# A change to a kernel

A Trainium2 kernel in raw Bass. Each change is traced through the code before it is run; then its result is given, and at the end why.

## The inputs

From the reference program:

~~~python
kernel_name = 'mk_seq_preln_d1_jaxref_r8_59a183'
~~~

The reference program's inputs, by name, type and shape:

~~~text
L0_attn_x: float32 [8, 512, 128]
L0_attn_qkv_w: float32 [128, 16, 192]
L0_attn_qkv_b: float32 [16, 192]
L0_attn_out_w: float32 [16, 64, 128]
L0_attn_out_b: float32 [128]
L0_ffn_Wqkv: float32 [6, 128, 3072]
L0_ffn_q_scale: float32 [6, 64]
L0_ffn_k_scale: float32 [6, 64]
L0_ffn_Wo: float32 [6, 1024, 128]
L0_ffn_ln_g: float32 [6, 128]
L0_ffn_ln_b: float32 [6, 128]
L0_ffn_W1: float32 [6, 128, 682]
L0_ffn_b1: float32 [6, 682]
L0_ffn_W2: float32 [6, 341, 128]
L0_ffn_b2: float32 [6, 128]
~~~

## The kernel

This version passes the check below. Parts that the changes do not touch are left out, as marked.

~~~python
from contextlib import ExitStack
import numpy as np
import concourse.bass as bass
from concourse import mybir
ALU = mybir.AluOpType
ACT = mybir.ActivationFunctionType
AX_X = mybir.AxisListType.X
F32 = mybir.dt.float32
BF16 = mybir.dt.bfloat16
P = 128
BATCH, SEQ, E = 8, 512, 128
HEADS, D = 16, 64
INNER = HEADS * D
PAIRS = HEADS // 2
QTILES = SEQ // P
# ... lines 16 to 18 left out
HCH = -(-DIM_INNER // P)
# ... lines 20 to 22 left out
MASKED = -1e30
# ... lines 24 to 28 left out
GROUPS = HEADS // 4
STEPS = GROUPS * KTILES
QK_CHUNKS = 4
# ... lines 32 to 34 left out
A_STEPS = HEADS * QTILES
# ... lines 36 to 40 left out
V_AT = {6: (0, 2), 7: (0, 3), 8: (0, 4), 13: (1, 0), 16: (1, 1)}
# ... lines 42 to 46 left out
def rotary_constants():
# ... lines 48 to 54 left out
    scale = base_scale[None, :] ** power[:, None]
# ... lines 56 to 60 left out
def mask_constants():
    d = np.arange(P)[:, None] - np.arange(P)[None, :]
    causal = np.where(d >= 0, 0.0, MASKED).astype(np.float32)
    band = np.where((d >= 0) & (d <= WINDOW), 0.0, MASKED).astype(np.float32)
    return causal, np.tile(band, (1, 4))
N_CONST = 4 + 2 + 2 + 6 + 1 + 2 + 2 * HCH + 1
WL_DMAS = 16 * (2 + HCH)
def build(nc, T, out, depth=DEPTH):
    ITEMS = depth * BATCH
    with ExitStack() as ctx:
# ... lines 71 to 76 left out
        YB = SEQ + 1
        yT = sb("yT", [P, BATCH * YB])
        w_qkv = sb("w_qkv", [P, 2, 3 * INNER])
        w_out = sb("w_out", [P, PAIRS, E])
        w1 = sb("w1", [P, 2 * DIM_INNER])
        w2 = sb("w2", [P, HCH, E])
        qT = sb("qT", [P, PAIRS, SEQ])
        kT = sb("kT", [P, PAIRS, SEQ])
# ... lines 85 to 91 stand in the diff
        sq = sb("sq", [P, 2, 512])
        prob = sb("prob", [P, 4, 512])
        probT = sb("probT", [P, 4, 4, P])
        hidden = sb("hidden", [P, HCH, SEQ])
        start = attnT[:].rearrange("p c q -> p (c q)")
        base_c = start[:, 0:512].rearrange("p (r t d) -> p r t d", r=2, t=QTILES)
        base_s = start[:, 512:1024].rearrange("p (r t d) -> p r t d", r=2, t=QTILES)
        scale_d = start[:, 1024:1024 + 2 * DEPTH * D].rearrange("p (r c) -> p r c", r=2)
        scale_sw = start[:, 2048:2048 + 2 * DEPTH * D].rearrange("p (r c) -> p r c", r=2)
        tab_c = sb("tab_c", [P, DEPTH, 2, QTILES, D])
        tab_s = sb("tab_s", [P, DEPTH, 2, QTILES, D])
        identf = sb("identf", [P, P])
        identb = sb("identb", [P, P], BF16)
        causal = sb("causal", [P, P], BF16)
        band = sb("band", [P, 4 * P], BF16)
        mean_w = sb("mean_w", [P, P])
        eps_c = sb("eps_c", [P, 1])
        lift_c = sb("lift_c", [P, 1])
        bq = sb("bq", [P, PAIRS])
        bk = sb("bk", [P, PAIRS])
        bv = sb("bv", [P, PAIRS])
        b_out = sb("b_out", [P, 1])
        ln_gb = sb("ln_gb", [P, 2, DEPTH])
        b1 = sb("b1", [P, 2, HCH, DEPTH])
        b2 = sb("b2", [P, DEPTH])
# ... lines 117 to 122 stand in the diff
        nm = sb("nm", [P, 4 * STEPS])
        rs = sb("rs", [P, 4 * STEPS])
        ri = sb("ri", [P, 4 * STEPS])
        x_tok = probT[:, 0]
        pj = [psum(f"pj{i}") for i in range(2)]
        pt = psum("pt")
        px = psum("px")
        ps = [psum(f"ps{i}") for i in range(2)]
# ... lines 131 to 137 stand in the diff
            gate_mm gate_out a_mm gelu prod w2_mm y2 tabs
            aq_mm aq_out ak_mm ak_out av_mm av_out a_scored a_maxed a_exped a_recip a_norm a_turned
            a_pt_even a_pt_odd a_pv a_o_out a_wo y0 fin_add fin_turned fin_out stored""".split()
        S = {k: sem(k) for k in names}
        block = ctx.enter_context(nc.Block())
        def first(n):
            return isinstance(n, int) and n == 0
        def second(n):
# ... lines 146 to 151 stand in the diff
                sp.dma_start(x_tok[:], T["x"][0].rearrange("(t p) e -> p t e", p=P)).then_inc(S["x_in"], 16)
                c = S["const_in"]
                sp.dma_start(identf[:], T["ident"]).then_inc(c, 16)
                sp.dma_start(mask_f, T["masks"]).then_inc(c, 16)
                for j in range(3):
                    sp.dma_start(w_qkv[:, 0, j * INNER:(j + 1) * INNER].rearrange("e (h d) -> e h d", d=D),
                                 T["a_qkv_w"][:, :, j * D:(j + 1) * D]).then_inc(S["wa_in"], 16)
                sp.dma_start(w_out[:], T["a_out_w"].rearrange("(c two) d e -> (two d) c e", two=2)).then_inc(S["wa_in"], 16)
                qkv_b = T["a_qkv_b"].rearrange("(c two) (j d) -> j two d c", two=2, j=3)
                for j, dst in enumerate((bq, bk, bv)):
                    for two in range(2):
                        sp.dma_start(dst[two * D:(two + 1) * D, :], qkv_b[j, two]).then_inc(c, 16)
                sp.dma_start(b_out[:], T["a_out_b"].unsqueeze(1)).then_inc(c, 16)
# ... lines 165 to 167 left out
                for r, name in enumerate(("q_scale", "k_scale")):
                    flat = T[name].rearrange("l d -> (l d)").unsqueeze(0).to_broadcast([P, DEPTH * D])
# ... lines 170 to 174 left out
                        lo = ag * DIM_INNER + i * P
                        sp.dma_start(b1[0:HROWS[i], ag, i], T["b1"][:, lo:lo + HROWS[i]].rearrange("l e -> e l")).then_inc(c, 16)
                sp.dma_start(b2[:], T["b2"].rearrange("l e -> e l")).then_inc(c, 16)
                sp.dma_start(w_qkv[:, 1], T["Wqkv"][0]).then_inc(S["wq_in"], 16)
# ... lines 179 to 187 stand in the diff
                    sp.dma_start(w1[:], T["W1"][bass.ds(l, 1)].rearrange("o e c -> e (o c)")).then_inc(S["wl_in"], 16)
                    for i in range(HCH):
                        sp.dma_start(w2[0:HROWS[i], i], T["W2"][bass.ds(l, 1), i * P:i * P + HROWS[i]].rearrange("o p e -> p (o e)")).then_inc(S["wl_in"], 16)
                sp.wait_ge(S["a_wo"], BATCH)
                load_rest(0)
                if depth > 1:
                    sp.wait_ge(S["qk_mm"], 1)
                    sp.dma_start(w_qkv[:, 0], T["Wqkv"][1]).then_inc(S["wq_in"], 16)
                if depth > 2:
                    with sp.Fori(1, depth - 1) as l:
                        sp.wait_ge(S["qk_mm"], l * (BATCH * QK_PER_ITEM) + 1)
                        sp.dma_start(w_qkv[:, bass.ds(l % 2, 1)], T["Wqkv"][bass.ds(l + 1, 1)].rearrange("o e c -> e o c")).then_inc(S["wq_in"], 16)
                        sp.wait_ge(S["w2_mm"], l * BATCH)
                        load_rest(l)
# ... lines 202 to 208 stand in the diff
                    sp.wait_ge(S["fin_add"], b)
                    sp.dma_start(xs[:], T["x1"][bass.ds(b, 1)].rearrange("o e s -> e (o s)")).then_inc(S["x1_in"], 16)
                    sp.wait_ge(S["fin_out"], b)
                    sp.dma_start(out[bass.ds(b - 1, 1)].rearrange("o (t p) e -> p (o t) e", p=P), x_tok[:]).then_inc(S["stored"], 16)
                sp.wait_ge(S["fin_out"], BATCH)
                sp.dma_start(out[BATCH - 1].rearrange("(t p) e -> p t e", p=P), x_tok[:]).then_inc(S["stored"], 16)
# ... lines 215 to 302 stand in the diff
                    pe.wait_ge(S["wq_in"], 16 * (n // BATCH) + 16)
                if t == 0 and c < 2:
                    if not first(n):
                        pe.wait_ge(S["v_out"], n * V_PER_ITEM - 1 + c)
                elif t == 1:
                    pe.wait_ge(S["v_out"], n * V_PER_ITEM + 1 + c)
                else:
                    pe.wait_ge(S["rotated"], n * QK_PER_ITEM + t * QK_CHUNKS + c - 1)
                pe.matmul(pj[c % 2][:], xs[:, t * P:(t + 1) * P], w_qkv[:, bass.ds((n // BATCH + 1) % 2, 1), c * 512:(c + 1) * 512].rearrange("p o c -> p (o c)"),
                          start=True, stop=True).then_inc(S["qk_mm"], 1)
            def project_v(n, kt):
                for g in range(2):
                    if kt < 3:
                        before = {0: QK_CHUNKS, 1: QK_CHUNKS + 2, 2: 4 * QK_CHUNKS}[kt]
                        pe.wait_ge(S["rotated"], n * QK_PER_ITEM + before - 1 + g)
                    else:
                        pe.wait_ge(S["v_out"], n * V_PER_ITEM + 2 * kt - 1 + g)
                    lo = 2 * INNER + g * 512
                    pe.matmul(pj[g][:], xs[:, kt * KT_STEP:kt * KT_STEP + P], w_qkv[:, bass.ds((n // BATCH + 1) % 2, 1), lo:lo + 512].rearrange("p o c -> p (o c)"),
                              start=True, stop=True).then_inc(S["v_mm"], 1)
# ... lines 323 to 332 left out
            def score(n, i):
                kt, g = divmod(i, GROUPS)
                if g == 0 and kt < QTILES:
                    pe.wait_ge(S["tqk_out"], n * QK_PER_ITEM + (kt + 1) * QK_CHUNKS)
                if not (first(n) and i < 2):
                    pe.wait_ge(S["exped"], n * STEPS + i - 1)
                pe.matmul(ps[i % 2][:], identb[:], band[:], start=True, stop=False, skip_group_check=True)
                r0 = kt * KT_STEP
                for j in range(4):
                    c, r = PAIRS // 2 * (g // 2) + j, (g % 2) * D
                    m = pe.matmul(ps[i % 2][:, j * P:(j + 1) * P], qT[r:r + D, c, r0:r0 + P], kT[r:r + D, c, r0:r0 + P],
                                  start=False, stop=True, skip_group_check=True)
                m.then_inc(S["scored"], 1)
            def turn(n, i):
                pe.wait_ge(S["pnorm"], n * STEPS + i + 1)
                if not (first(n) and i == 0):
                    pe.wait_ge(S["pt_out"], n * STEPS + i)
                for j in range(4):
                    m = pe.transpose(pt[:, j * P:(j + 1) * P], prob[:, i % 4, j * P:(j + 1) * P], identf[:])
                m.then_inc(S["pturned"], 1)
            def weigh(n, i):
                late = 1 - i % 2
                n, k = at(n, i - late)
                kt, g = divmod(k, GROUPS)
                if not late:
                    pe.wait_ge(S["pt_out"], n * STEPS + k + 1)
                    if g == 1:
                        pe.wait_ge(S["v_out"], n * V_PER_ITEM + 2 * kt + 2)
                    if not (first(n) and k == 1):
                        pe.wait_ge(S["o_out"], n * O_PER_ITEM + k // 2)
                c0 = 0 if kt == 0 else WINDOW
                for j in range(2 * late, 2 * late + 2):
                    for r in range(2):
                        h = 2 * (PAIRS // 2 * (g // 2) + j) + r
                        m = pe.matmul(pa[r * D:(r + 1) * D, j * P + c0:(j + 1) * P],
                                      V[:, kt, h * D:(h + 1) * D], probT[:, (k - 1 + r) % 4, j, c0:P],
                                      start=True, stop=True, skip_group_check=True)
                if late:
                    m.then_inc(S["pv_done"], 1)
            def project_out(n, c):
                if c == 0:
                    pe.wait_ge(S["wl_in"], (n // BATCH + 1) * WL_DMAS)
# ... lines 375 to 381 left out
            def ffn_gate(n, i):
                if i == 0:
                    pe.wait_ge(S["ln_done"], n + BATCH + 1)
# ... lines 385 to 387 left out
                pe.matmul(pf[0:HROWS[i], :], w1[:, lo:lo + HROWS[i]], xn[:], start=True, stop=True).then_inc(S["gate_mm"], 1)
            def ffn_up(n, i):
# ... lines 390 to 393 left out
                pe.matmul(pf[0:HROWS[i], :], w1[:, i * P:i * P + HROWS[i]], xn[:], start=True, stop=True).then_inc(S["a_mm"], 1)
            def ffn_down(n, i):
                if i == 0:
                    pe.wait_ge(S["prod"], n * HCH + HCH)
                m = pe.matmul(pf[:], w2[0:HROWS[i], i], hidden[0:HROWS[i], i], start=(i == 0), stop=(i == HCH - 1))
                if i == HCH - 1:
                    m.then_inc(S["w2_mm"], 1)
            def ffn_share(n, i, half):
                k = 2 * i + half
# ... lines 403 to 408 stand in the diff
                if k in (21, 23, 25):
                    ffn_gate(n - 1, k // 2 - 10)
                if k in (27, 30, 32):
# ... lines 412 to 414 left out
            def item(n, before=True, after=True):
                def is_on(table, i):
                    return i in table and (after or not table[i][0])
                for i in range(STEPS):
# ... lines 419 to 426 left out
                    if is_on(V_AT, i) and both:
                        o, kt = V_AT[i]
# ... lines 429 to 438 left out
                    if is_on(V_AT, i) and not both:
                        o, kt = V_AT[i]
# ... lines 441 to 463 left out
            weigh(last, STEPS - 2)
            weigh(last, STEPS - 1)
            weigh(ITEMS, 0)
# ... lines 467 to 469 left out
            with pe.Fori(1, BATCH + 1) as b:
                pe.wait_ge(S["fin_add"], b)
                for t in range(QTILES):
                    m = pe.transpose(px[:, t * P:(t + 1) * P], xin[:, t * P:(t + 1) * P], identf[:])
# ... lines 474 to 489 stand in the diff
            dve.tensor_copy(causal[:], mask_f[:, 0:P])
            dve.tensor_scalar(bq[:], bq[:], 1.0 / 8.0, None, ALU.mult)
            for r in range(2):
                v = scale_d[:, r].rearrange("p (l s j) -> p l s j", s=2, j=D // 2)
                dve.tensor_copy(scale_sw[:, r].rearrange("p (l s j) -> p l s j", s=2, j=D // 2), v[:, :, ::-1, :])
            dve.tensor_copy(band[:], mask_f[:, P:5 * P]).then_inc(S["consts"], 1)
            dve.wait_ge(S["consts"], 1)
            for l in range(depth):
                for r in range(2):
                    sd = scale_d[:, r, l * D:(l + 1) * D].unsqueeze(1).to_broadcast([P, QTILES, D])
                    ss = scale_sw[:, r, l * D:(l + 1) * D].unsqueeze(1).to_broadcast([P, QTILES, D])
# ... lines 501 to 541 stand in the diff
                else:
                    dve.wait_ge(S["v_mm"], n * V_PER_ITEM)
                shifted((n % BATCH) * YB, xs, S["xs_ok"])
            def rotate(n, t, c):
# ... lines 546 to 549 left out
                dve.tensor_reduce(n2[:, t % 2, 8 * c:8 * c + 8], sq[:, c % 2].rearrange("p (h d) -> p h d", d=D),
                                  AX_X, ALU.add).then_inc(S["summed"], 1)
# ... lines 552 to 558 left out
                dve.tensor_tensor(rot_s[:, c % 2].rearrange("p (h s j) -> p h s j", s=2, j=D // 2),
                                  swapped, ts, ALU.mult).then_inc(S["rotated"], 1)
# ... lines 561 to 563 left out
            def normalise(n, t):
# ... lines 565 to 567 left out
                dve.tensor_tensor(v, v, rn[:, t % 2, 0:HEADS].unsqueeze(2).to_broadcast([P, HEADS, D]), ALU.mult).then_inc(S["q_normed"], 1)
            def row_max(n, i):
                dve.wait_ge(S["scored"], n * STEPS + i + 1)
                dve.tensor_reduce(nm[:, 4 * i:4 * i + 4], ps[i % 2][:].rearrange("p (h k) -> p h k", h=4),
                                  AX_X, ALU.max, negate=True).then_inc(S["maxed"], 1)
            def inverse_sum(n, i):
                dve.wait_ge(S["exped"], n * STEPS + i + 1)
                dve.reciprocal(ri[:, 4 * i:4 * i + 4], rs[:, 4 * i:4 * i + 4]).then_inc(S["recipd"], 1)
            def copy_turned(n, i):
                dve.wait_ge(S["pturned"], n * STEPS + i + 1)
                if not (first(n) and i < 4):
                    dve.wait_ge(S["pv_done"], n * (STEPS // 2) + i // 2 - 1)
                dve.tensor_copy(probT[:, i % 4], pt[:].rearrange("p (h q) -> p h q", h=4)).then_inc(S["pt_out"], 1)
            def y_of(n):
                return yT[:, bass.ds((n % BATCH) * YB + 1, SEQ)]
            def add_attention(n):
                dve.wait_ge(S["wo_half"], 2 * n + 2)
                dve.tensor_tensor(y_of(n), y_of(n), pf[:], ALU.add).then_inc(S["y1"], 1)
# ... lines 586 to 592 stand in the diff
                dve.wait_ge(S["ln_rstd"], n + 2 * BATCH + 1)
                dve.tensor_tensor(xn[:], xn[:], rstd[:], ALU.mult).then_inc(S["ln_scaled"], 1)
                dve.wait_ge(S["ln_scaled"], n + 1)
                dve.tensor_scalar(xn[:], xn[:], ln_gb[:, 0, bass.ds(l, 1)], ln_gb[:, 1, bass.ds(l, 1)], ALU.mult, ALU.add).then_inc(S["ln_done"], 1)
            def ffn_product(n, i):
# ... lines 598 to 600 left out
                dve.scalar_tensor_tensor(out=hidden[0:M, i], in0=pf[0:M, :], scalar=b1[0:M, 0, i, bass.ds(n // BATCH, 1)],
                                         in1=hidden[0:M, i], op0=ALU.add, op1=ALU.mult).then_inc(S["prod"], 1)
            def add_ffn(n):
                dve.wait_ge(S["w2_mm"], n + 1)
                dve.scalar_tensor_tensor(out=y_of(n), in0=pf[:], scalar=b2[:, bass.ds(n // BATCH, 1)], in1=y_of(n),
                                         op0=ALU.add, op1=ALU.add).then_inc(S["y2"], 1)
# ... lines 607 to 657 left out
            for b in range(BATCH):
                if b >= 1:
                    dve.wait_ge(S["fin_out"], b)
                dve.wait_ge(S["x1_in"], b * 16 + 16)
# ... lines 662 to 670 stand in the diff
                act.wait_ge(S["ln_log"], k + 1)
                act.activation(rstd[:], rstd[:], ACT.Exp, scale=-0.5).then_inc(S["ln_rstd"], 1)
# ... lines 673 to 714 stand in the diff
                if not (first(n) and t == 0 and c < 2):
                    act.wait_ge(S["summed"], u - 1)
                act.activation(sq[:, c % 2], pj[c % 2][:], ACT.Square).then_inc(S["squared"], 1)
            def inverse_norm(n, t):
                act.wait_ge(S["n2_ok"], n * QTILES + t + 1)
                act.activation(rn[:, t % 2], n2[:, t % 2], ACT.Ln, scale=NORM_LIFT).then_inc(S["rn_log"], 1)
                act.wait_ge(S["rn_log"], n * QTILES + t + 1)
                act.activation(rn[:, t % 2], rn[:, t % 2], ACT.Exp, scale=-0.5, bias=lift_c[:, 0:1]).then_inc(S["rn_ok"], 1)
            def copy_qk(n, t, j):
                act.wait_ge(S["tqk"], n * QK_PER_ITEM + t * QK_CHUNKS + j + 1)
                dst = (qT, kT)[j // 2]
                act.activation(dst[:, 4 * (j % 2):4 * (j % 2) + 4, t * P:(t + 1) * P],
                               px[:].rearrange("p (c q) -> p c q", c=4), ACT.Copy).then_inc(S["tqk_out"], 1)
            def copy_v(n, kt):
                for g in range(2):
                    act.wait_ge(S["v_mm"], n * V_PER_ITEM + 2 * kt + g + 1)
                    act.activation(V[:, kt, g * 512:(g + 1) * 512], pj[g][:], ACT.Copy).then_inc(S["v_out"], 1)
            def exponentials(n, i):
# ... lines 733 to 735 left out
                for j in range(4):
                    m = act.activation(prob[:, i % 4, j * P:(j + 1) * P], ps[i % 2][:, j * P:(j + 1) * P], ACT.Exp,
                                       bias=nm[:, 4 * i + j:4 * i + j + 1], accum_out=rs[:, 4 * i + j:4 * i + j + 1])
                m.then_inc(S["exped"], 1)
            def copy_out(n, i):
                act.wait_ge(S["pv_done"], n * (STEPS // 2) + i // 2 + 1)
                kt, half = i // GROUPS, (i % GROUPS) // 2
# ... lines 743 to 745 left out
                act.activation(attnT[:, 4 * half:4 * half + 4, kt * KT_STEP + c0:kt * KT_STEP + P],
                               pa[:].rearrange("p (c q) -> p c q", c=4)[:, :, c0:P], ACT.Copy).then_inc(S["o_out"], 1)
# ... lines 748 to 764 left out
            def item(n, before=True, after=True):
                def is_on(table, i):
                    return i in table and (after or not table[i][0])
                for i in range(STEPS):
# ... lines 769 to 776 left out
                    if is_on(V_AT, i) and both:
                        o, kt = V_AT[i]
# ... lines 779 to 789 left out
                    if is_on(V_AT, i) and not both:
                        o, kt = V_AT[i]
# ... lines 792 to 821 left out
        def _(pool):
            def add(n, t, c):
# ... lines 824 to 867 left out
def kernel(**inputs):
# ... lines 869 to 879 left out
    causal, band = mask_constants()
# ... lines 881 to 888 left out
~~~

## The check

Each version is built for the chip and then run in the instruction-level simulator with its race detector on. The run must end, and the outputs must be finite and agree with the reference within bounds. A version can fail by a data race, a semaphore race, a deadlock, NaN or inf, wrong values, a read of memory that it has not written, or a refusal by the build. The simulator fills memory that was never written with NaN and refuses most reads of bytes that still belong to an earlier tile. The race detector takes semaphore waits and drains, with what follows from them, as order. Queue order serves between TensorE's matmuls and transposes, except in the row-tile case below; on another engine it does not order a compute instruction's write after an earlier compute instruction's read, whatever the distance. It also counts as data races, when nothing orders them, two engines on one PSUM bank and 32-partition quadrant, reads included; two matmuls from different row tiles of one tiling mode into one bank and quadrant; and two Pool instructions in which different Q7 cores both read or both write the same 16 partitions, the cores being counted from each operand's start partition. A wait on an engine's compute instruction covers its earlier compute instructions. Most reads of SBUF or PSUM bytes last written under another tensor's name are refused, padding included.

## Change 1, to the kernel above

~~~diff
--- before.py
+++ after.py
@@ -85,7 +85,7 @@
         V = sb("V", [P, KTILES, INNER])
         attnT = sb("attnT", [P, PAIRS, SEQ])
         qkn = sb("qkn", [P, 2, 2 * INNER])
-        probT_a = qkn[:].rearrange("p a (k q) -> p a k q", q=SEQ)
+        probT_a = qkn[:].rearrange("p a (k q) -> p (a k) q", q=SEQ)
         rot_c = sb("rot_c", [P, 2, 512])
         rot_s = sb("rot_s", [P, 2, 512])
         mask_f = rot_c[:].rearrange("p a c -> p (a c)")[:, 0:5 * P]
@@ -117,6 +117,7 @@
         xs = sb("xs", [P, SEQ])
         xin = sb("xin", [P, SEQ])
         xn = sb("xn", [P, SEQ])
+        xc = hidden[:, 0]
         rstd = hidden[:, HCH - 1]
         n2 = sb("n2", [P, 2, 2 * HEADS])
         rn = sb("rn", [P, 2, 2 * HEADS])
@@ -131,7 +132,7 @@
         po = [psum(f"po{i}") for i in range(2)]
         pa, pf = po
         pturn = [pt, px]
-        names = """const_in consts wa_in wq_in wl_in x_in x_turned x1_stored x1_in zeroed
+        names = """const_in consts wa_in wq_in wl_in x_in x_turned x_copied x1_sum x_kept x1_stored x1_in zeroed
             ln_src ln_mean ln_centred ln_squared ln_var ln_log ln_rstd ln_scaled ln_done
             xs_ok qk_mm squared summed rotated added n2_ok rn_log rn_ok q_normed k_normed tqk tqk_out
             v_mm v_out scored maxed exped recipd pnorm pturned pt_out pv_done o_out wo_half y1
@@ -146,6 +147,14 @@
             return isinstance(n, int) and n == 1
         def at(n, i):
             return (n, i) if i >= 0 else (n - 1, i + STEPS)
+        def at_a(b, s):
+            return (b, s) if s >= 0 else (b - 1, s + A_STEPS)
+        def ln_first(b):
+            return 0 if first(b) else 2 * b - 1
+        def ln_second(b):
+            return 2 * BATCH - 1 if isinstance(b, int) and b == BATCH - 1 else 2 * b + 2
+        def pair_tile(s):
+            return s // (2 * QTILES), s % (2 * QTILES) // 2
         @block.sync
         def _(sp):
             with nc.allow_non_contiguous_dma(reason="small vectors, once"):
@@ -179,9 +188,9 @@
                 with sp.Fori(1, BATCH) as b:
                     sp.wait_ge(S["x_turned"], b)
                     sp.dma_start(x_tok[:], T["x"][bass.ds(b, 1)].rearrange("o (t p) e -> p (o t) e", p=P)).then_inc(S["x_in"], 16)
-                    sp.wait_ge(S["ln_src"], b * 2)
+                    sp.wait_ge(S["x1_sum"], b)
                     sp.dma_start(T["x1"][bass.ds(b - 1, 1)].rearrange("o e s -> e (o s)"), xin[:]).then_inc(S["x1_stored"], 16)
-                sp.wait_ge(S["ln_src"], BATCH * 2)
+                sp.wait_ge(S["x1_sum"], BATCH)
                 sp.dma_start(T["x1"][BATCH - 1], xin[:]).then_inc(S["x1_stored"], 16)
                 def load_rest(l):
                     sp.dma_start(w_out[:], T["Wo"][bass.ds(l, 1)].rearrange("o (c p) e -> p (o c) e", p=P)).then_inc(S["wl_in"], 16)
@@ -202,7 +211,7 @@
                 if depth > 1:
                     sp.wait_ge(S["w2_mm"], (depth - 1) * BATCH)
                     load_rest(depth - 1)
-                sp.wait_ge(S["x1_stored"], 16 * BATCH + 16)
+                sp.wait_ge(S["x1_stored"], 16 * BATCH)
                 sp.wait_ge(S["y2"], ITEMS)
                 sp.dma_start(xs[:], T["x1"][0]).then_inc(S["x1_in"], 16)
                 with sp.Fori(1, BATCH) as b:
@@ -215,88 +224,145 @@
                 sp.wait_ge(S["stored"], 16 * BATCH)
         @block.tensor
         def _(pe):
-            def mean(bank, k):
-                pe.wait_ge(S["ln_src"], k + 1)
-                pe.matmul(bank[:], mean_w[:], xin[:], start=True, stop=True).then_inc(S["ln_mean"], 1)
+            def mean(bank, k, src=xin):
+                pe.matmul(bank[:], mean_w[:], src[:], start=True, stop=True).then_inc(S["ln_mean"], 1)
             def variance(bank, k):
                 pe.wait_ge(S["ln_squared"], k + 1)
                 pe.matmul(bank[:], mean_w[:], rstd[:], start=True, stop=True).then_inc(S["ln_var"], 1)
             pe.wait_ge(S["consts"], 1)
             pe.wait_ge(S["wa_in"], 64)
             pe.wait_ge(S["zeroed"], 1)
-            with pe.Fori(0, BATCH) as b:
+            def turn_x(b):
                 pe.wait_ge(S["x_in"], b * 16 + 16)
+                if not first(b):
+                    pe.wait_ge(S["aq_out"], b * PAIRS)
                 for t in range(QTILES):
-                    m = pe.transpose(px[:, t * P:(t + 1) * P], x_tok[:, t], identf[:])
+                    m = pe.transpose(pj[0][:, t * P:(t + 1) * P], x_tok[:, t], identf[:])
                 m.then_inc(S["x_turned"], 1)
-                mean(pj[1], b * 2)
-                variance(pj[0], b * 2)
-                pe.wait_ge(S["ln_done"], b + 1)
-                def project_qk(c):
-                    if c == 1:
-                        pe.wait_ge(S["av_out"], b * (2 * QTILES) + 2 * QTILES)
-                    elif c >= 2:
-                        pe.wait_ge(S["aq_out"], b * PAIRS + c)
-                    pe.matmul(pj[0][:], w_qkv[:, 0, c * P:(c + 1) * P], xn[:], start=True, stop=True).then_inc(S["aq_mm"], 1)
-                    if c >= 2:
-                        pe.wait_ge(S["ak_out"], b * PAIRS + c)
-                    pe.matmul(pj[1][:], w_qkv[:, 0, INNER + c * P:INNER + (c + 1) * P], xn[:], start=True, stop=True).then_inc(S["ak_mm"], 1)
-                def project_v(t, g):
+            def x_mean(b):
+                if not first(b):
+                    pe.wait_ge(S["ak_out"], b * PAIRS)
+                pe.wait_ge(S["x_copied"], b + 1)
+                mean(pj[1], ln_first(b), xs)
+            def project_qk_a(b, c):
+                if c == 0:
+                    pe.wait_ge(S["ln_done"], b + 1)
+                elif c == 2 and not first(b):
+                    pe.wait_ge(S["ln_centred"], ln_second(b - 1) + 1)
+                elif c == 2:
+                    pe.wait_ge(S["av_out"], 2 * QTILES - 1)
+                else:
+                    pe.wait_ge(S["aq_out"], b * PAIRS + c)
+                pe.matmul(pj[0][:], w_qkv[:, 0, c * P:(c + 1) * P], xn[:], start=True, stop=True).then_inc(S["aq_mm"], 1)
+                if c == 2 and not first(b):
+                    pe.wait_ge(S["ln_log"], ln_second(b - 1) + 1)
+                elif c == 2:
+                    pe.wait_ge(S["av_out"], 2 * QTILES)
+                elif c > 0:
+                    pe.wait_ge(S["ak_out"], b * PAIRS + c)
+                pe.matmul(pj[1][:], w_qkv[:, 0, INNER + c * P:INNER + (c + 1) * P], xn[:], start=True, stop=True).then_inc(S["ak_mm"], 1)
+            def project_v_a(b, t):
+                for g in range(2):
                     if t == 0:
-                        pe.wait_ge(S["aq_out"] if g == 0 else S["ak_out"], b * PAIRS + 1)
+                        pe.wait_ge(S["aq_out"] if g == 0 else S["ak_out"], b * PAIRS + 2)
                     else:
                         pe.wait_ge(S["av_out"], b * (2 * QTILES) + 2 * t + g - 1)
                     lo = 2 * INNER + g * 512
                     pe.matmul(pj[g][:], xn[:, t * P:(t + 1) * P], w_qkv[:, 0, lo:lo + 512], start=True, stop=True).then_inc(S["av_mm"], 1)
-                def score(s):
-                    h, qt = divmod(s, QTILES)
-                    r = (h % 2) * D
-                    if qt == 0 and h % 2 == 0:
-                        pe.wait_ge(S["ak_out"], b * PAIRS + h // 2 + 1)
-                    if s >= 2:
-                        pe.wait_ge(S["a_exped"], b * A_STEPS + s - 1)
-                    n = (qt + 1) * P
-                    pe.matmul(ps[s % 2][:, n - P:n], identb[:], causal[:], start=True, stop=False, skip_group_check=True)
-                    pe.matmul(ps[s % 2][:, 0:n], qT[r:r + D, h // 2, qt * P:n], kT[r:r + D, h // 2, 0:n],
-                              start=False, stop=True, skip_group_check=True).then_inc(S["a_scored"], 1)
-                def turn(s):
-                    qt = s % QTILES
-                    pe.wait_ge(S["a_norm"], b * A_STEPS + s + 1)
-                    if s >= 2:
-                        pe.wait_ge(S["a_pt_odd"] if s % 2 else S["a_pt_even"], b * (A_STEPS // 2) + s // 2)
-                    for kt in range(qt + 1):
-                        m = pe.transpose(pturn[s % 2][:, kt * P:(kt + 1) * P], prob[:, s % 4, kt * P:(kt + 1) * P], identf[:])
-                    m.then_inc(S["a_turned"], 1)
-                def weigh(h):
-                    c, r = divmod(h, 2)
-                    pe.wait_ge(S["a_pt_even"], b * (A_STEPS // 2) + (h + 1) * (QTILES // 2))
-                    pe.wait_ge(S["a_pt_odd"], b * (A_STEPS // 2) + (h + 1) * (QTILES // 2))
-                    if r == 0 and c >= 2:
+            def score_a(b, s):
+                c, qt = pair_tile(s)
+                r = (s % 2) * D
+                if s % (2 * QTILES) == 0:
+                    pe.wait_ge(S["ak_out"], b * PAIRS + c + 1)
+                if not (first(b) and s < 2):
+                    pe.wait_ge(S["a_exped"], b * A_STEPS + s - 1)
+                n = (qt + 1) * P
+                pe.matmul(ps[s % 2][:, n - P:n], identb[:], causal[:], start=True, stop=False, skip_group_check=True)
+                pe.matmul(ps[s % 2][:, 0:n], qT[r:r + D, c, qt * P:n], kT[r:r + D, c, 0:n],
+                          start=False, stop=True, skip_group_check=True).then_inc(S["a_scored"], 1)
+            def turn_a(b, s):
+                qt = pair_tile(s)[1]
+                pe.wait_ge(S["a_norm"], b * A_STEPS + s + 1)
+                if not (first(b) and s < 2):
+                    pe.wait_ge(S["a_pt_odd"] if s % 2 else S["a_pt_even"], b * (A_STEPS // 2) + s // 2)
+                for kt in range(qt + 1):
+                    m = pe.transpose(pturn[s % 2][:, kt * P:(kt + 1) * P], prob[:, s % 4, kt * P:(kt + 1) * P], identf[:])
+                m.then_inc(S["a_turned"], 1)
+            def weigh_a(b, s):
+                c, qt = pair_tile(s)
+                pe.wait_ge(S["a_pt_even"], b * (A_STEPS // 2) + s // 2 + 1)
+                pe.wait_ge(S["a_pt_odd"], b * (A_STEPS // 2) + s // 2 + 1)
+                if c == 0:
+                    pe.wait_ge(S["av_out"], b * (2 * QTILES) + 2 * qt + 2)
+                if qt == 0:
+                    if not (first(b) and c < 2):
                         pe.wait_ge(S["a_o_out"], b * PAIRS + c - 1)
-                    for kt in range(QTILES):
-                        m = pe.matmul(po[c % 2][r * D:(r + 1) * D, kt * P:SEQ], V[:, kt, h * D:(h + 1) * D],
-                                      probT_a[:, h % 2, kt, kt * P:SEQ], start=(kt == 0), stop=(kt == QTILES - 1),
+                    if c == 1 and not first(b):
+                        pe.wait_ge(S["x1_sum"], b)
+                for kt in range(qt + 1):
+                    for r in range(2):
+                        h = 2 * c + r
+                        m = pe.matmul(po[c % 2][r * D:(r + 1) * D, qt * P:(qt + 1) * P], V[:, kt, h * D:(h + 1) * D],
+                                      probT_a[:, (s + r) % 8, kt * P:(kt + 1) * P], start=(kt == 0), stop=(kt == qt),
                                       skip_group_check=True)
-                    m.then_inc(S["a_pv"], 1)
-                project_qk(0)
-                for t in range(QTILES):
-                    for g in range(2):
-                        project_v(t, g)
-                for s in range(A_STEPS + 4):
-                    if s < A_STEPS:
-                        score(s)
-                    if 2 <= s < A_STEPS + 2:
-                        turn(s - 2)
-                    if s % (2 * QTILES) == 3 and s // (2 * QTILES) + 1 < PAIRS:
-                        project_qk(s // (2 * QTILES) + 1)
-                    if s >= 4 and (s - 4) % QTILES == QTILES - 1:
-                        weigh((s - 4) // QTILES)
-                pe.wait_ge(S["a_o_out"], b * PAIRS + PAIRS)
-                for c in range(PAIRS):
-                    m = pe.matmul(pj[0][:], w_out[:, c], attnT[:, c], start=(c == 0), stop=(c == PAIRS - 1))
-                m.then_inc(S["a_wo"], 1)
-                mean(pj[1], b * 2 + 1)
-                variance(pj[0], b * 2 + 1)
+                m.then_inc(S["a_pv"], 1)
+            def project_out_a(b, c):
+                if c == 0:
+                    pe.wait_ge(S["a_o_out"], b * PAIRS + PAIRS)
+                m = pe.matmul(po[1][:], w_out[:, c], attnT[:, c], start=(c == 0), stop=(c == PAIRS - 1))
+                if c == PAIRS - 1:
+                    m.then_inc(S["a_wo"], 1)
+            def sequence(b, before=True, after=True):
+                for s in range(A_STEPS):
+                    score_a(b, s)
+                    if s >= 2 or before:
+                        turn_a(*at_a(b, s - 2))
+                    if s % 2 == 1 and (s >= 5 or before):
+                        weigh_a(*at_a(b, s - 5))
+                    if 3 <= s < 3 + QTILES:
+                        project_v_a(b, s - 3)
+                    if s % 8 == 5 and 5 < s < 56:
+                        project_qk_a(b, s // 8 + 1)
+                    if before:
+                        if 5 <= s < 9:
+                            project_out_a(b - 1, 2 * (s - 5))
+                            project_out_a(b - 1, 2 * (s - 5) + 1)
+                        if s == 10:
+                            pe.wait_ge(S["av_out"], b * (2 * QTILES) + 2 * QTILES - 1)
+                            pe.wait_ge(S["x1_sum"], b)
+                            mean(pj[0], ln_second(b - 1))
+                        if s == 12:
+                            pe.wait_ge(S["av_out"], b * (2 * QTILES) + 2 * QTILES)
+                            variance(pj[1], ln_second(b - 1))
+                    if after:
+                        if s == 55:
+                            turn_x(b + 1)
+                        if s == 57:
+                            x_mean(b + 1)
+                        if s == 59:
+                            variance(pj[0], ln_first(b + 1))
+                        if s == 61:
+                            project_qk_a(b + 1, 0)
+                        if s == 62:
+                            project_qk_a(b + 1, 1)
+            turn_x(0)
+            x_mean(0)
+            variance(pj[0], ln_first(0))
+            project_qk_a(0, 0)
+            project_qk_a(0, 1)
+            sequence(0, before=False)
+            with pe.Fori(1, BATCH - 1) as b:
+                sequence(b)
+            sequence(BATCH - 1, after=False)
+            turn_a(BATCH - 1, A_STEPS - 2)
+            weigh_a(BATCH - 1, A_STEPS - 4)
+            turn_a(BATCH - 1, A_STEPS - 1)
+            weigh_a(BATCH - 1, A_STEPS - 2)
+            for c in range(PAIRS):
+                project_out_a(BATCH - 1, c)
+            pe.wait_ge(S["x1_sum"], BATCH)
+            mean(pj[0], ln_second(BATCH - 1))
+            variance(pj[1], ln_second(BATCH - 1))
             def project_qk(n, t, c):
                 if t == 0 and c == 0:
                     pe.wait_ge(S["xs_ok"], n + 1)
@@ -403,6 +469,7 @@
                 if 4 <= k < 4 + PAIRS:
                     project_out(n - 1, k - 4)
                 if k == 14:
+                    pe.wait_ge(S["ln_src"], n)
                     mean(pf, n - 1 + 2 * BATCH)
                 if k == 17:
                     variance(pf, n - 1 + 2 * BATCH)
@@ -474,16 +541,16 @@
                 m.then_inc(S["fin_turned"], 1)
         @block.vector
         def _(dve):
-            def centre(bank, k):
+            def centre(bank, k, src=xin, dst=xn):
                 dve.wait_ge(S["ln_mean"], k + 1)
-                dve.tensor_tensor(xn[:], xin[:], bank[:], ALU.subtract).then_inc(S["ln_centred"], 1)
+                dve.tensor_tensor(dst[:], src[:], bank[:], ALU.subtract).then_inc(S["ln_centred"], 1)
             def shifted(base, dst, done):
                 dve.tensor_scalar(dst[0:D, :], yT[0:D, bass.ds(base + 1, SEQ)], 1.0, None, ALU.mult)
                 dve.tensor_scalar(dst[D:P, :], yT[D:P, bass.ds(base, SEQ)], 1.0, None, ALU.mult).then_inc(done, 1)
             dve.memset(mean_w[:], 1.0 / E)
             dve.memset(eps_c[:], EPS)
             dve.memset(lift_c[:], 0.5 * float(np.log(NORM_LIFT)))
-            dve.memset(hidden[:], 0.0).then_inc(S["x1_stored"], 16)
+            dve.memset(hidden[:], 0.0)
             dve.memset(yT[:], 0.0).then_inc(S["zeroed"], 1)
             dve.wait_ge(S["const_in"], 16 * N_CONST)
             dve.tensor_copy(identb[:], identf[:])
@@ -501,41 +568,79 @@
                     dve.tensor_tensor(tab_c[:, l, r], base_c[:, r], sd, ALU.mult)
                     m = dve.tensor_tensor(tab_s[:, l, r], base_s[:, r], ss, ALU.mult)
             m.then_inc(S["tabs"], 1)
-            with dve.Fori(0, BATCH) as b:
+            def take_x(b):
                 dve.wait_ge(S["x_turned"], b + 1)
-                dve.wait_ge(S["x1_stored"], b * 16 + 16)
-                dve.tensor_copy(xin[:], px[:]).then_inc(S["ln_src"], 1)
-                dve.wait_ge(S["ln_src"], b * 2 + 1)
-                centre(pj[1], b * 2)
-                dve.wait_ge(S["ln_rstd"], b * 2 + 1)
+                dve.tensor_copy(xs[:], pj[0][:]).then_inc(S["x_copied"], 1)
+            def x_centre(b):
+                dve.wait_ge(S["x_copied"], b + 1)
+                centre(pj[1], ln_first(b), src=xs)
+            def x_scale(b):
+                dve.wait_ge(S["ln_rstd"], ln_first(b) + 1)
                 dve.tensor_tensor(xn[:], xn[:], rstd[:], ALU.mult).then_inc(S["ln_done"], 1)
-                for s in range(A_STEPS + 2):
-                    if s < A_STEPS:
-                        n = (s % QTILES + 1) * P
-                        dve.wait_ge(S["a_scored"], b * A_STEPS + s + 1)
-                        dve.tensor_reduce(nm[:, s:s + 1], ps[s % 2][:, 0:n], AX_X, ALU.max, negate=True).then_inc(S["a_maxed"], 1)
-                    if 1 <= s <= A_STEPS:
-                        k = s - 1
-                        n = (k % QTILES + 1) * P
-                        dve.wait_ge(S["a_exped"], b * A_STEPS + k + 1)
-                        dve.reciprocal(ri[:, k:k + 1], rs[:, k:k + 1]).then_inc(S["a_recip"], 1)
-                        dve.wait_ge(S["a_recip"], b * A_STEPS + k + 1)
-                        dve.tensor_scalar(prob[:, k % 4, 0:n], prob[:, k % 4, 0:n], ri[:, k:k + 1], None, ALU.mult).then_inc(S["a_norm"], 1)
-                    if s >= 2 and s % 2 == 0:
-                        k = s - 2
-                        h, qt = divmod(k, QTILES)
-                        n = (qt + 1) * P
-                        dve.wait_ge(S["a_turned"], b * A_STEPS + k + 1)
-                        if h >= 2 and qt == 0:
-                            dve.wait_ge(S["a_pv"], b * HEADS + h - 1)
-                        dve.tensor_copy(probT_a[:, h % 2, 0:qt + 1, qt * P:(qt + 1) * P],
-                                        pturn[k % 2][:, 0:n].rearrange("p (k q) -> p k q", q=P)).then_inc(S["a_pt_even"], 1)
+            def keep_x(b):
+                if not first(b):
+                    dve.wait_ge(S["x1_stored"], b * 16)
+                dve.tensor_scalar(xin[:], xs[:], 1.0, None, ALU.mult).then_inc(S["x_kept"], 1)
+            def row_max_a(b, s):
+                n = (pair_tile(s)[1] + 1) * P
+                dve.wait_ge(S["a_scored"], b * A_STEPS + s + 1)
+                dve.tensor_reduce(nm[:, s:s + 1], ps[s % 2][:, 0:n], AX_X, ALU.max, negate=True).then_inc(S["a_maxed"], 1)
+            def divide_a(b, s):
+                n = (pair_tile(s)[1] + 1) * P
+                dve.wait_ge(S["a_exped"], b * A_STEPS + s + 1)
+                dve.reciprocal(ri[:, s:s + 1], rs[:, s:s + 1]).then_inc(S["a_recip"], 1)
+                dve.wait_ge(S["a_recip"], b * A_STEPS + s + 1)
+                dve.tensor_scalar(prob[:, s % 4, 0:n], prob[:, s % 4, 0:n], ri[:, s:s + 1], None, ALU.mult).then_inc(S["a_norm"], 1)
+            def copy_turned_a(b, s):
+                n = (pair_tile(s)[1] + 1) * P
+                dve.wait_ge(S["a_turned"], b * A_STEPS + s + 1)
+                if not (first(b) and s < 8):
+                    dve.wait_ge(S["a_pv"], b * (A_STEPS // 2) + s // 2 - 3)
+                dve.tensor_scalar(probT_a[:, s % 8, 0:n], pturn[0][:, 0:n], 1.0, None, ALU.mult).then_inc(S["a_pt_even"], 1)
+            def add_x(b):
                 dve.wait_ge(S["a_wo"], b + 1)
-                dve.scalar_tensor_tensor(out=xin[:], in0=pj[0][:], scalar=b_out[:, 0:1], in1=xin[:], op0=ALU.add, op1=ALU.add).then_inc(S["ln_src"], 1)
-                dve.wait_ge(S["ln_src"], b * 2 + 2)
-                centre(pj[1], b * 2 + 1)
-                dve.wait_ge(S["ln_rstd"], b * 2 + 2)
-                dve.tensor_tensor(yT[:, bass.ds(b * YB + 1, SEQ)], xn[:], rstd[:], ALU.mult).then_inc(S["y0"], 1)
+                dve.wait_ge(S["x_kept"], b + 1)
+                dve.scalar_tensor_tensor(out=xin[:], in0=po[1][:], scalar=b_out[:, 0:1], in1=xin[:], op0=ALU.add, op1=ALU.add).then_inc(S["x1_sum"], 1)
+            def y_scale(b):
+                dve.wait_ge(S["ln_rstd"], ln_second(b) + 1)
+                dve.tensor_tensor(yT[:, bass.ds(b * YB + 1, SEQ)], xc, rstd, ALU.mult).then_inc(S["y0"], 1)
+            def sequence(b, before=True, after=True):
+                for s in range(A_STEPS):
+                    row_max_a(b, s)
+                    if s >= 1 or before:
+                        divide_a(*at_a(b, s - 1))
+                    if s % 2 == 0 and (s >= 2 or before):
+                        copy_turned_a(*at_a(b, s - 2))
+                    if before:
+                        if s == 9:
+                            add_x(b - 1)
+                        if s == 11:
+                            dve.wait_ge(S["x1_sum"], b)
+                            centre(pj[0], ln_second(b - 1), dst=xc)
+                        if s == 14:
+                            y_scale(b - 1)
+                    if s == 20:
+                        keep_x(b)
+                    if after:
+                        if s == 56:
+                            take_x(b + 1)
+                        if s == 58:
+                            x_centre(b + 1)
+                        if s == 61:
+                            x_scale(b + 1)
+            take_x(0)
+            x_centre(0)
+            x_scale(0)
+            sequence(0, before=False)
+            with dve.Fori(1, BATCH - 1) as b:
+                sequence(b)
+            sequence(BATCH - 1, after=False)
+            divide_a(BATCH - 1, A_STEPS - 1)
+            copy_turned_a(BATCH - 1, A_STEPS - 2)
+            add_x(BATCH - 1)
+            dve.wait_ge(S["x1_sum"], BATCH)
+            centre(pj[0], ln_second(BATCH - 1), dst=xc)
+            y_scale(BATCH - 1)
             def shift_for_qkv(n):
                 if first(n):
                     dve.wait_ge(S["y0"], BATCH)
@@ -586,7 +691,7 @@
                 dve.wait_ge(S["y1"], n + 1)
                 shifted((n % BATCH) * YB, xin, S["ln_src"])
             def ffn_centre(n):
-                dve.wait_ge(S["ln_src"], n + 2 * BATCH + 1)
+                dve.wait_ge(S["ln_src"], n + 1)
                 centre(pf, n + 2 * BATCH)
             def ffn_scale(n):
                 l = n // BATCH
@@ -662,9 +767,9 @@
                 dve.tensor_tensor(xin[:], xs[:], yT[:, b * YB + 1:(b + 1) * YB], ALU.add).then_inc(S["fin_add"], 1)
         @block.scalar
         def _(act):
-            def square_centred(k):
+            def square_centred(k, src=xn):
                 act.wait_ge(S["ln_centred"], k + 1)
-                act.activation(rstd[:], xn[:], ACT.Square).then_inc(S["ln_squared"], 1)
+                act.activation(rstd[:], src[:], ACT.Square).then_inc(S["ln_squared"], 1)
             def inverse_deviation(bank, k):
                 act.wait_ge(S["ln_var"], k + 1)
                 act.activation(rstd[:], bank[:], ACT.Ln, bias=eps_c[:, 0:1]).then_inc(S["ln_log"], 1)
@@ -673,42 +778,71 @@
             act.preload_act_table_set("natural_log_exp_and_others")
             act.wait_ge(S["zeroed"], 1)
             act.wait_ge(S["consts"], 1)
-            with act.Fori(0, BATCH) as b:
-                square_centred(b * 2)
-                inverse_deviation(pj[0], b * 2)
-                def copy_qk(c):
-                    act.wait_ge(S["aq_mm"], b * PAIRS + c + 1)
-                    act.activation(qT[:, c], pj[0][:], ACT.Identity, bias=bq[:, c:c + 1], scale=1.0 / 8.0).then_inc(S["aq_out"], 1)
-                    act.wait_ge(S["ak_mm"], b * PAIRS + c + 1)
-                    act.activation(kT[:, c], pj[1][:], ACT.Identity, bias=bk[:, c:c + 1]).then_inc(S["ak_out"], 1)
-                copy_qk(0)
-                for t in range(QTILES):
-                    for g in range(2):
-                        act.wait_ge(S["av_mm"], b * (2 * QTILES) + 2 * t + g + 1)
-                        act.activation(V[:, t, g * 512:(g + 1) * 512], pj[g][:], ACT.Copy).then_inc(S["av_out"], 1)
-                for s in range(A_STEPS + 5):
-                    if s < A_STEPS:
-                        n = (s % QTILES + 1) * P
-                        act.wait_ge(S["a_maxed"], b * A_STEPS + s + 1)
-                        if s >= 4:
-                            act.wait_ge(S["a_turned"], b * A_STEPS + s - 3)
-                        act.activation(prob[:, s % 4, 0:n], ps[s % 2][:, 0:n], ACT.Exp, bias=nm[:, s:s + 1],
-                                       accum_out=rs[:, s:s + 1]).then_inc(S["a_exped"], 1)
-                    if 2 <= s < A_STEPS + 2 and s % 2 == 1:
-                        k = s - 2
-                        h, qt = divmod(k, QTILES)
-                        n = (qt + 1) * P
-                        act.wait_ge(S["a_turned"], b * A_STEPS + k + 1)
-                        act.activation(probT_a[:, h % 2, 0:qt + 1, qt * P:(qt + 1) * P],
-                                       pturn[k % 2][:, 0:n].rearrange("p (k q) -> p k q", q=P), ACT.Copy).then_inc(S["a_pt_odd"], 1)
-                    if s % (2 * QTILES) == 3 and s // (2 * QTILES) + 1 < PAIRS:
-                        copy_qk(s // (2 * QTILES) + 1)
-                    if s >= 5 and (s - 5) % (2 * QTILES) == 2 * QTILES - 1:
-                        c = (s - 5) // (2 * QTILES)
-                        act.wait_ge(S["a_pv"], b * HEADS + 2 * c + 2)
-                        act.activation(attnT[:, c], po[c % 2][:], ACT.Identity, bias=bv[:, c:c + 1]).then_inc(S["a_o_out"], 1)
-                square_centred(b * 2 + 1)
-                inverse_deviation(pj[0], b * 2 + 1)
+            def copy_qk_a(b, c):
+                act.wait_ge(S["aq_mm"], b * PAIRS + c + 1)
+                act.activation(qT[:, c], pj[0][:], ACT.Identity, bias=bq[:, c:c + 1], scale=1.0 / 8.0).then_inc(S["aq_out"], 1)
+                act.wait_ge(S["ak_mm"], b * PAIRS + c + 1)
+                act.activation(kT[:, c], pj[1][:], ACT.Identity, bias=bk[:, c:c + 1]).then_inc(S["ak_out"], 1)
+            def copy_v_a(b, t):
+                for g in range(2):
+                    act.wait_ge(S["av_mm"], b * (2 * QTILES) + 2 * t + g + 1)
+                    act.activation(V[:, t, g * 512:(g + 1) * 512], pj[g][:], ACT.Copy).then_inc(S["av_out"], 1)
+            def exponentials_a(b, s):
+                n = (pair_tile(s)[1] + 1) * P
+                act.wait_ge(S["a_maxed"], b * A_STEPS + s + 1)
+                if not (first(b) and s < 4):
+                    act.wait_ge(S["a_turned"], b * A_STEPS + s - 3)
+                act.activation(prob[:, s % 4, 0:n], ps[s % 2][:, 0:n], ACT.Exp, bias=nm[:, s:s + 1],
+                               accum_out=rs[:, s:s + 1]).then_inc(S["a_exped"], 1)
+            def copy_turned_a(b, s):
+                n = (pair_tile(s)[1] + 1) * P
+                act.wait_ge(S["a_turned"], b * A_STEPS + s + 1)
+                if not (first(b) and s < 8):
+                    act.wait_ge(S["a_pv"], b * (A_STEPS // 2) + s // 2 - 3)
+                act.activation(probT_a[:, s % 8, 0:n], pturn[1][:, 0:n], ACT.Copy).then_inc(S["a_pt_odd"], 1)
+            def copy_out_a(b, c):
+                act.wait_ge(S["a_pv"], b * (A_STEPS // 2) + QTILES * (c + 1))
+                if c == 0 and not first(b):
+                    act.wait_ge(S["a_wo"], b)
+                act.activation(attnT[:, c], po[c % 2][:], ACT.Identity, bias=bv[:, c:c + 1]).then_inc(S["a_o_out"], 1)
+            def sequence(b, before=True, after=True):
+                for s in range(A_STEPS):
+                    exponentials_a(b, s)
+                    if s % 2 == 1 and (s >= 3 or before):
+                        copy_turned_a(*at_a(b, s - 2))
+                    if s % 8 == 4 and (s > 4 or before):
+                        m, k = at_a(b, s - 12)
+                        copy_out_a(m, k // 8)
+                    if 4 <= s < 4 + QTILES:
+                        copy_v_a(b, s - 4)
+                    if s % 8 == 5 and 5 < s < 56:
+                        copy_qk_a(b, s // 8 + 1)
+                    if before:
+                        if s == 11:
+                            square_centred(ln_second(b - 1), src=xc)
+                        if s == 13:
+                            inverse_deviation(pj[1], ln_second(b - 1))
+                    if after:
+                        if s == 58:
+                            square_centred(ln_first(b + 1))
+                        if s == 60:
+                            inverse_deviation(pj[0], ln_first(b + 1))
+                        if s == 62:
+                            copy_qk_a(b + 1, 0)
+                        if s == 63:
+                            copy_qk_a(b + 1, 1)
+            square_centred(ln_first(0))
+            inverse_deviation(pj[0], ln_first(0))
+            copy_qk_a(0, 0)
+            copy_qk_a(0, 1)
+            sequence(0, before=False)
+            with act.Fori(1, BATCH - 1) as b:
+                sequence(b)
+            sequence(BATCH - 1, after=False)
+            copy_turned_a(BATCH - 1, A_STEPS - 1)
+            copy_out_a(BATCH - 1, PAIRS - 1)
+            square_centred(ln_second(BATCH - 1), src=xc)
+            inverse_deviation(pj[1], ln_second(BATCH - 1))
             def square(n, t, c):
                 u = n * QK_PER_ITEM + t * QK_CHUNKS + c
                 act.wait_ge(S["qk_mm"], u + 1)
~~~

### Trace

1. The diff, hunk by hunk.
   - `probT_a` becomes eight slots in `qkn`. `xc = hidden[:, 0]` is new.
   - New semaphores are `x_copied`, `x1_sum` and `x_kept`. New helpers are `at_a`, `ln_first`, `ln_second` and `pair_tile`.
   - SP: the x1 stores wait on `x1_sum`, and the final wait is `16 * BATCH`.
   - PE: phase A becomes a software pipeline, `sequence(b)`, over `pj`, `ps`, `pt`/`px` and `po`. `mean` loses its inner wait, and k == 14 gains `ln_src` n.
   - DVE: the memset no longer increments `x1_stored`. Phase A is pipelined with `take_x`, `x_centre`, `keep_x`, `add_x` and `y_scale`. `ffn_centre` waits n + 1.
   - ACT: `square_centred` gets a source, and phase A is pipelined in the same way.

2. Do the layer-norm numbers agree with execution order? `ln_first(0)` = 0 and `ln_first(1)` = 1 (sequence 0, s = 57 to 60). `ln_second(0)` = 2 falls in sequence 1, then `ln_first(2)` = 3, and so on to `ln_first(7)` = 13, `ln_second(6)` = 14 and `ln_second(7)` = 15. That makes sixteen in order, as `2 * BATCH` in phase B needs. `ln_done` gets 8 from `x_scale`, as `n + BATCH + 1` needs. `ln_src` is now raised only by phase B's `shifted`, so item m waits for m + 1 on both DVE and PE. The numbering holds.

3. `x1_stored`: eight DMAs give 128, which equals `16 * BATCH`. In trip b, `keep_x(b)` waits for 16b, meaning the stores of items 0 to b-1. SP issues store b-1 after `x1_sum` >= b, raised by `add_x(b - 1)` at s = 9, before `keep_x` at s = 20. No cycle arises there.

4. Is `xin` still being read when `keep_x` writes it? PE's mean is covered by the `ln_mean` wait. DVE's own centre read is covered because `y_scale` waits on `ln_rstd`, which ACT raises only after `ln_centred`. For `xs`, `take_x(b+1)` at s = 56 follows `a_exped` waits that pass through `a_maxed` increments later than `keep_x`. Both buffers are ordered.

5. `probT_a` slots: the copy of s = 8 overwrites slot 0 and waits for `a_pv` >= 32b + 1, which is the weigh of steps 0 and 1. At s = 63 the count is 32b + 28, the weigh of steps 54 and 55. Each slot is free when rewritten.

6. `po` banks: `weigh_a` with c = 0 waits for `a_o_out` >= 8b - 1, so pair 6 has been read. With c = 1 it waits for 8b and for `x1_sum` >= b, so `add_x` has read `po[1]`. `project_out_a` at s = 5 waits for `a_o_out` >= 8b. ACT raises that at s = 4 after PE's `weigh_a` of step 62 at s = 3. The banks are guarded.

7. `pj` banks in sequence 0. `project_qk_a(0, 2)` at s = 13 takes the `first(b)` branch and waits for `av_out` 7 and 8, raised by `copy_v_a` at s = 4 to 7. At s = 55 `turn_x(1)` waits for `aq_out` >= 8, raised at ACT s = 53. At s = 57 `x_mean(1)` waits for `ak_out` >= 8 and `x_copied` >= 2, the latter from DVE s = 56. Variance at 59 follows ACT's square at 58, ACT's inverse deviation comes at 60, and `x_scale` at 61. PE then projects c = 0 and 1. Sequence 0 runs through. After it `ln_log` stands at 2, for indices 0 and 1.

8. `pj` banks in sequence 1, where b is the loop variable, so `first(b)` is false. At s = 10 mean 2 goes into `pj[0]` and at s = 12 variance 2 goes into `pj[1]`. At s = 13 PE runs `project_qk_a(b, 2)`. The q half waits for `ln_centred` >= 3, which DVE gives at s = 11. The k half waits on `pe.wait_ge(S["ln_log"], ln_second(b - 1) + 1)`, which is `ln_log` >= 3. Who raises the third `ln_log`, and when?
   - Only `inverse_deviation` increments `ln_log`. The third is ACT's `if s == 13: inverse_deviation(pj[1], ln_second(b - 1))`.
   - Within ACT's s = 13, the order is `exponentials_a`, `copy_turned_a`, then `if s % 8 == 5 and 5 < s < 56: copy_qk_a(b, s // 8 + 1)`, and only afterwards the `if before:` block. 13 % 8 = 5, so `copy_qk_a(b, 2)` comes first.
   - `copy_qk_a(1, 2)` waits for `aq_mm` >= 11, which PE's q half gives. It then waits for `ak_mm` >= 1 * 8 + 2 + 1 = 11.
   - The eleventh `ak_mm` is exactly the k-half matmul that stands behind `ln_log` >= 3 on PE.

9. Can anything break the ring? `ak_mm` is 8 after sequence 0's eight pairs less those hoisted: c = 0 to 7 of item 0 give 8, and c = 0 and 1 of item 1, hoisted at s = 61 and 62, give 10. No other line raises `ak_mm`. ACT's queue is strict FIFO by the Trainium skill's TensorE page, and its waits stand in program order, so `inverse_deviation` cannot overtake. PE's MATMULs also stay in order. ACT holds for `ak_mm` 11, PE holds for `ln_log` 3, and DVE then stalls at `y_scale` on `ln_rstd`. The stall does not depend on timing.

10. Remaining places. `V` is rewritten by ACT after `av_mm`, whose matmul follows PE's weigh of step 62 in s = 3. `attnT` for c = 0 waits on `a_wo`. `xc` and `rstd` lie in different parts of `hidden`, provided HCH exceeds 1 (`DIM_INNER` is left out), and both are memset before `zeroed`. Every operand form is one that VectorE or ScalarE may take, with one PSUM input at most. No earlier fault appears in sequence 0.

11. Weighing: the orders checked in steps 3 to 7 hold up to the second item. The ring of step 8 is met on every schedule in the first trip of the loop, s = 13. The forecast is a deadlock between ACT's `ak_mm` wait and PE's `ln_log` wait.

Verdict before the run: it deadlocks (chance of passing: 3 in 100).

### Result

The version deadlocked.

~~~text
DeadlockException: Deadlock detected!
simulate(): machine quiescent with 15 timeline(s) still parked — deadlock:
  Core 0: PE waits for ACT, ACT waits for PE.
  The program has branches, so an instruction said to be still to come may never run.
  Core 0: PE is stuck at I-1252 (Matmult, kernel.py:263): ln_log (Sem118) is 2 and must be >= 3. ACT I-8117 (Activation, kernel.py:775) would add 1, but comes 1 instruction after I-8115, where ACT is stuck; 6 more instructions would add to it.
  Core 0: ACT is stuck at I-8115 (Activation, kernel.py:785): ak_mm (Sem158) is 10 and must be >= 11. PE I-1252 (Matmult, kernel.py:263) would add 1, but PE is stuck at it; 13 
~~~

## Trying a fix

Step 8 of the trace found this ring. The message has PE short of the third `ln_log` (2 of 3) and ACT short of the eleventh `ak_mm` (10 of 11); its last line is cut. `inverse_deviation` has to precede `copy_qk_a(b, 2)` on ACT, so s = 12 serves, with PE's guard kept.

~~~diff
--- before.py
+++ after.py
@@ -821,5 +821,5 @@
                         if s == 11:
                             square_centred(ln_second(b - 1), src=xc)
-                        if s == 13:
+                        if s == 12:
                             inverse_deviation(pj[1], ln_second(b - 1))
                     if after:
~~~

ACT at s = 12 needs only `ln_var` from PE's s = 12. That matmul needs the square of ACT's s = 11, older `av_out` counts, and a turn and score fed by earlier steps. ACT can then raise `ln_log` before it waits for `ak_mm` 11, and `pj[1]` stays guarded. No count changes, and the hoisted norm at s = 58 to 62 shows no like ring. The remaining risk is a fault in later trips or the handover to phase B, which the deadlock hid. Chance of passing: 88 in 100.

The patched version passed the check.

The run confirms that this order of `inverse_deviation` and `copy_qk_a(b, 2)` ends the deadlock, and that nothing it hid fails the check; the patched version was not run on a chip. The patch cures the fault: each wait and count stays, as does the pipelining. It gives up one step of slack, since ACT now waits for `ln_var` before `exponentials_a(b, 13)`. No other printed place needs the same mend.

## Why change 1 failed

A wait can be met only if no instruction that it needs stands behind it in a ring of queues. That follows from the code's waits together with in-order issue on each engine; the Trainium skill's TensorE page gives ScalarE as strict FIFO and keeps MATMULs in program order. By that, a chip would hang too; not run.

Before the change the second norm came after the item's last `copy_qk`, so no projection waited for it while ACT held a copy ahead.

The trace in hindsight. The forecast was right. Step 8 decided it, and step 9's count holds.

Step 9 is false in one detail: "DVE then stalls at `y_scale` on `ln_rstd`". At s = 14 `row_max_a(b, 14)` comes first and waits for `a_scored` >= 64 + 15 = 79, while PE, stuck at s = 13, has raised 78. DVE stops there. The ring itself is unaffected.

Step 10's separation of `xc` and `rstd` rested on the left-out `DIM_INNER`; the patched version uses both unchanged, which settles it for the simulator.

To carry over. When software-pipelining interleaves two users of one PSUM bank, compare the order of both tasks on the producing and the draining engine: a drain whose matmul waits for another task's release must not be queued ahead of that release.
